# A change to a kernel

A Trainium2 kernel in Tile. Each change is traced through the code before it is run; then its result is given, and at the end why.

## The inputs

From the reference program:

~~~python
kernel_name = 'mk_adj_preln_d4_adj_128_7f21da'
~~~

The reference program's inputs, by name, type and shape:

~~~text
x: float32 [2708, 128]
adj: float32 [2708, 2708]
L0_gnn_weight: float32 [128, 128]
L0_gnn_att_src: float32 [1, 128]
L0_gnn_att_dst: float32 [1, 128]
L1_gnn_weight: float32 [128, 128]
L2_gnn_W_n: float32 [128, 128]
L2_gnn_b_n: float32 [128]
L2_gnn_W_c: float32 [128, 128]
L2_gnn_b_c: float32 [128]
L2_gnn_gamma: float32 [128]
L2_gnn_beta: float32 [128]
L3_gnn_W: float32 [128, 128]
L3_gnn_a: float32 [1, 256]
~~~

## The kernel

This version passes the check below. Parts that the changes do not touch are left out, as marked.

~~~python
from contextlib import ExitStack
import concourse.bass as bass
import concourse.tile as tile
from concourse import mybir
from concourse.masks import make_identity
from concourse._compat import with_exitstack
F32 = mybir.dt.float32
BF16 = mybir.dt.bfloat16
I32 = mybir.dt.int32
F32R = mybir.dt.float32r
AF = mybir.ActivationFunctionType
ALU = mybir.AluOpType
AX = mybir.AxisListType
@with_exitstack
def kernel_body(
    ctx: ExitStack,
    tc: tile.TileContext,
    x: bass.AP,
    adj: bass.AP,
    adj_t: bass.AP,
    w0: bass.AP,
    att_src: bass.AP,
# ... lines 23 to 33 left out
):
    nc = tc.nc
    P = 128
    N, D = x.shape
    assert D == P
    T = -(-N // P)
    TF = N // P
    NPAD = T * P
    TAIL = N - TF * P
    HALF = N // 2
    BW = 452
    CUTS = [0, BW, 2 * BW, HALF, HALF + BW, HALF + 2 * BW, N]
    BLK = list(zip(CUTS[:-1], CUTS[1:]))
    NB = len(BLK)
    NSTREAM, NKEEP = 4, 3
    E0 = [(c, min(c + 512, N)) for c in range(0, N, 512)]
    TILES = [range(c // P, min(c // P + 4, T)) for c, _ in E0]
    CUT = 3 * 512
    NLAST = 4
    def rows(t):
        return min(P, N - t * P)
    def fill(a, src, t):
        if rows(t) < P:
            nc.gpsimd.memset(a, 0.0)
        nc.sync.dma_start(a[: rows(t), :], src[t * P : t * P + rows(t), :])
        return a
    def cols(t):
        return slice(t * P, (t + 1) * P)
    def vcols(t):
        return slice(t * P, t * P + rows(t))
    dram = ctx.enter_context(tc.tile_pool(name="dram", bufs=1, space=bass.MemoryType.DRAM))
    const = ctx.enter_context(tc.tile_pool(name="const", bufs=1))
    big = ctx.enter_context(tc.tile_pool(name="big", bufs=1))
    small = ctx.enter_context(tc.tile_pool(name="small", bufs=2))
    stage = ctx.enter_context(tc.tile_pool(name="stage", bufs=4))
    ps_acc = ctx.enter_context(tc.tile_pool(name="ps_acc", bufs=1, space=bass.MemoryType.PSUM))
    ps = ctx.enter_context(tc.tile_pool(name="ps", bufs=2, space=bass.MemoryType.PSUM))
    def bank():
        return ps.tile([P, 512], F32, tag="bank", name="bank")
    def acc_bank(b):
        return ps_acc.tile([P, 512], F32, tag=f"acc{b}", name=f"acc{b}")
    xs = big.tile([P, T, D], F32, name="xs")
# ... lines 76 to 82 left out
    ident = const.tile([P, P], F32, name="ident")
    make_identity(nc, ident)
    ones = const.tile([P, P], F32, name="ones")
    nc.gpsimd.memset(ones, 1.0)
    neg_half = const.tile([P, T], F32, name="neg_half")
    nc.gpsimd.memset(neg_half, -0.5)
    def load(name, shape, src, queue):
        t = const.tile(shape, F32, name=name)
        queue.dma_start(t, src)
        return t
    def vectors(name, vs, queue):
        row = const.tile([len(vs), P], F32, name=name + "_r")
        for i, v in enumerate(vs):
            queue.dma_start(row[i : i + 1, :], v.rearrange("(o p) -> o p", o=1))
        p = bank()
        nc.tensor.transpose(p[:, : len(vs)], row, ident[: len(vs), : len(vs)])
        t = const.tile([P, len(vs)], F32, name=name)
        nc.vector.tensor_copy(t, p[:, : len(vs)])
        return t
    w0_sb = load("w0_sb", [P, P], w0, nc.scalar)
    att = vectors("att", (att_src[0], att_dst[0]), nc.scalar)
    def transposed(name, w):
        p = bank()
        nc.tensor.transpose(p[:, :P], w, ident)
        t = const.tile([P, P], F32, name=name)
        nc.vector.tensor_copy(t, p[:, :P])
        return t
    def with_scores(name, w_rhs, w_lhs, pair):
        e = const.tile([P, P + 2], F32, name=name)
        nc.vector.tensor_copy(e[:, :P], w_rhs)
        p = bank()
        nc.tensor.matmul(p[:, :2], w_lhs, pair, start=True, stop=True)
        nc.vector.tensor_copy(e[:, P:], p[:, :2])
        spread = const.tile([P, 2, P], F32, name=name + "_s")
        for i in range(2):
            nc.vector.tensor_copy(spread[:, i, :], e[:, P + i : P + i + 1].to_broadcast([P, P]))
        return e, spread
    w0_ext, w0_spread = with_scores("w0_ext", transposed("w0_t", w0_sb), w0_sb, att)
    hn = big.tile([P, T, D], F32, name="hn")
    hT = big.tile([P, NPAD], F32, name="hT")
    hs = big.tile([P, T, P + 2], F32, name="hs")
    yT = big.tile([P, NPAD], F32, name="yT")
    row_a = big.tile([P, NPAD], F32, name="row_a")
    row_b = big.tile([P, NPAD], F32, name="row_b")
    nc.gpsimd.memset(yT[:, N:], 0.0)
    def inv_sqrt(dst, src, add):
        n = src.shape[-1]
        s = small.tile([P, T], F32, tag="isq", name="isq")
        nc.vector.tensor_scalar_add(s[:, :n], src, add)
        nc.gpsimd.tensor_tensor(dst, s[:, :n], neg_half[:, :n], ALU.pow)
    st = big.tile([P, T, 6], F32, name="st")
    mv = big.tile([P, T, 2], F32, name="mv")
    rstd = big.tile([P, T], F32, name="rstd")
    shift = big.tile([P, T], F32, name="shift")
    def layernorm(b, dst, factor=None):
        ts = slice(TILES[b][0], TILES[b][-1] + 1)
# ... lines 139 to 145 left out
        for t in TILES[b]:
            nc.scalar.activation(
                dst[:, t, :], xs[:, t, :], AF.Relu, bias=shift[:, t : t + 1], scale=rstd[:, t : t + 1]
            )
    def turned(p, src, tiles, flat=None):
        for q, t in enumerate(tiles):
            nc.tensor.transpose(p[:, cols(q)], src[:, cols(t)] if flat else src[:, t, :], ident)
    def spans(b):
        lo = E0[b][0]
        return slice(lo, lo + len(TILES[b]) * P)
    def project(ext, t0, p):
        w = P + 2
        n = min(3, T - t0)
        for t in range(t0, t0 + n):
            nc.tensor.matmul(p[:, (t - t0) * w : (t - t0 + 1) * w], hT[:, cols(t)], ext, start=True, stop=True)
        nc.vector.tensor_copy(hs[:, t0 : t0 + n, :].rearrange("p t w -> p (t w)"), p[:, : n * w])
    def evacuate(b, dst, acc):
        lo, hi = E0[b]
        if b % 2:
            nc.vector.tensor_copy(dst[:, lo:hi], acc[:, : hi - lo])
        else:
            nc.scalar.copy(dst[:, lo:hi], acc[:, : hi - lo])
    def aggregate(stationary, moving, accs, start, stop, blocks=range(NB)):
        parts = stationary if isinstance(stationary, list) else [stationary]
        for b in blocks:
            lo, hi = E0[b]
            for i, w in enumerate(parts):
                nc.tensor.matmul(
                    accs[b][:, : hi - lo],
                    w,
                    moving[:, lo:hi],
                    start=start and i == 0,
                    stop=stop and i == len(parts) - 1,
                )
    def product(order, stationary, load, blocks, finish):
        accs = [acc_bank(b) for b in range(NB)]
        for i, t in enumerate(order[:-NLAST]):
            a = load(t)
            aggregate(stationary(t), a, accs, i == 0, False)
        last = [(t, load(t)) for t in order[-NLAST:]]
        for b in blocks:
            for t, a in last:
                aggregate(stationary(t), a, accs, False, t == order[-1], [b])
            finish(b, accs[b])
    with ExitStack() as stack:
        keep = stack.enter_context(tc.tile_pool(name="keep", bufs=1))
        stream = stack.enter_context(tc.tile_pool(name="stream", bufs=NSTREAM))
        ctx2 = stack.enter_context(ExitStack())
        kept = {}
        pools = [stream]
        edge_pool = tc.tile_pool(name="edge", bufs=3)
        edge = edge_pool.__enter__()
        def load_rows(src, t):
            if src is adj and t >= T - NKEEP:
                a = kept[t] = keep.tile([P, N], F32, tag=f"keep{t}", name=f"keep{t}")
            else:
                pool = pools[0]
                pools.append(pools.pop(0))
                a = pool.tile([P, N], F32, tag="a", name="a")
            return fill(a, src, t)
# ... lines 206 to 218 left out
        e_hi = const.tile([P, T], F32, name="e_hi")
        e_lo = const.tile([P, T], F32, name="e_lo")
        e_neg = const.tile([P, T], F32, name="e_neg")
# ... lines 222 to 224 left out
        pick = const.tile([P, len(E0), len(E0)], F32, name="pick")
# ... lines 226 to 228 left out
        deg = const.tile([P, T], F32, name="deg")
        nc.gpsimd.memset(deg, 0.0)
        accs = [acc_bank(b) for b in range(NB)]
        den = bank()
        ndone, held, waiting = 0, {}, []
        def degrees(t, a):
            row_sum = nc.scalar.activation(hT[:, :N], a, AF.Identity, accum_out=deg[:, t : t + 1])
            if t < 3:
                tc.keep_in_program_order(row_sum)
        for t in range(T):
# ... lines 239 to 241 left out
            for h, (h0, h1) in enumerate(((0, CUT), (CUT, N))):
                w = h1 - h0
                tau = edge.tile([P, w], F32, tag=f"tau{h}", name=f"tau{h}", bufs=3)
# ... lines 245 to 257 left out
                if t % 3 or t == TF:
                    for b in range(3 * h, 3 * h + 3):
# ... lines 260 to 267 left out
                        ndone += 1
            waiting.append((t, a))
            if t >= 3:
                degrees(*waiting.pop(0))
            if t == 6:
                w1_sb = load("w1_sb", [P, P], w1, nc.sync)
# ... lines 274 to 285 left out
        deg1 = const.tile([P, T], F32, name="deg1")
        nc.vector.tensor_scalar_add(deg1, deg, 1.0)
        dis = const.tile([P, T], F32, name="dis")
        inv_sqrt(dis, deg1, 1e-8)
        den_sb = small.tile([8, 512], F32, tag="den_sb", name="den_sb", bufs=1)
# ... lines 291 to 294 left out
        rden = small.tile([P, 4, 8], F32, tag="rden", name="rden", bufs=1)
# ... lines 296 to 309 left out
        more = ctx2.enter_context(tc.tile_pool(name="more", bufs=3))
        pools = [stream] * NSTREAM + [more] * 3
        rdeg = const.tile([P, T], F32, name="rdeg")
        nc.vector.scalar_tensor_tensor(rdeg, deg, 0.0, deg, ALU.is_equal, ALU.add)
        nc.vector.reciprocal(rdeg, rdeg)
        rdeg_d = dram.tile([NPAD], F32, name="rdeg_d")
        nc.scalar.dma_start(rdeg_d.rearrange("(t p) -> p t", p=P), rdeg)
        nc.scalar.dma_start(row_a[:, :N], rdeg_d[:N].partition_broadcast(P))
        def load_plus_one(t):
            a = load_rows(adj_t, t)
            r = rows(t)
            nc.vector.tensor_add(a[:r, vcols(t)], a[:r, vcols(t)], ident[:r, :r])
            return a
        h2 = hs[:, :, :P]
        def finish1(b, acc):
            evacuate(b, yT, acc)
            n = len(TILES[b])
            p = bank()
            o = stage.tile([P, 4, P], F32, tag="o", name="o", bufs=2)
            for q, t in enumerate(TILES[b]):
                nc.tensor.matmul(p[:, cols(q)], yT[:, cols(t)], w1_sb, start=True, stop=True)
            for q, t in enumerate(TILES[b]):
                nc.scalar.activation(o[:, q, :], p[:, cols(q)], AF.Relu, scale=dis[:, t : t + 1])
            ts = slice(TILES[b][0], TILES[b][-1] + 1)
            nc.vector.tensor_add(xs[:, ts, :], xs[:, ts, :], o[:, :n, :])
            layernorm(b, h2)
        product(list(range(T)), lambda t: hn[:, t, :], load_plus_one, [4, 5, 0, 1, 2, 3], finish1)
        bias = small.tile([P, 1], F32, tag="bias", name="bias")
        nc.vector.tensor_add(bias, vecs[:, 0:1], vecs[:, 1:2])
        st2 = small.tile([P, NB, 6], F32, tag="st2", name="st2", bufs=1)
        tot = small.tile([P, 8], F32, tag="tot", name="tot", bufs=1)
        turns = list(range(NB))
        low = const.tile([P, T], F32, name="low")
        nc.gpsimd.memset(low, 0.0)
        unchecked = []
        def low_bits(t, a):
            junk = (yT, row_b)[t % 2][:, :N]
            bits = junk.bitcast(I32)
            m = nc.vector.tensor_scalar(bits, a.bitcast(I32), 0xFFF, None, ALU.bitwise_and)
            n = nc.scalar.activation(junk, bits, AF.Identity, accum_out=low[:, t : t + 1])
            if len(unchecked) > 1:
                tc.keep_in_program_order(m)
                tc.keep_in_program_order(n)
        def load_with_turn(t):
            a = kept[t] if t in kept else load_rows(adj, t)
            unchecked.append((t, a))
            if 3 <= t < TF - 2 or t == TF:
                for _ in range(min(2, len(unchecked))):
                    low_bits(*unchecked.pop(0))
            if t not in kept and turns:
                b = turns.pop(0)
                p = bank()
                turned(p, h2, TILES[b])
                nc.vector.tensor_copy(hT[:, spans(b)], p[:, : len(TILES[b]) * P])
            return a
        def finish2(b, acc):
            lo, hi = E0[b]
            nc.vector.tensor_mul(yT[:, lo:hi], acc[:, : hi - lo], row_a[:, lo:hi])
            p = bank()
            nc.tensor.matmul(p[:, : hi - lo], wc_t, hT[:, lo:hi], start=True, stop=False)
            nc.tensor.matmul(p[:, : hi - lo], wn_t, yT[:, lo:hi], start=False, stop=True)
            nc.scalar.activation(row_b[:, lo:hi], p[:, : hi - lo], AF.Identity, bias=bias)
            nc.vector.bn_stats(st2[:, b, :], row_b[:, lo:hi])
        order2 = [TF - 2, TF - 1] + list(range(TF - 2)) + [TF]
        product(order2, lambda t: h2[:, t, :], load_with_turn, range(NB), finish2)
        assert not unchecked
        nc.vector.bn_aggr(tot[:, 0:2], st2)
        inv_sqrt(tot[:, 4:5], tot[:, 1:2], 1e-5)
        nc.vector.tensor_mul(tot[:, 5:6], vecs[:, 2:3], tot[:, 4:5])
        nc.vector.scalar_tensor_tensor(tot[:, 2:3], tot[:, 0:1], -1.0, tot[:, 5:6], ALU.mult, ALU.mult)
        nc.vector.tensor_add(tot[:, 6:7], tot[:, 2:3], vecs[:, 3:4])
    CH = P - 4
    NC = T
    NE = T
    NS = 2 * NE
    c_col, r_col = hs[:, :, P], hs[:, :, P + 1]
    xw_d = dram.tile([NPAD, D], F32, name="xw_d")
    pre_d = dram.tile([4 * NC, N], F32, name="pre_d")
    keepers = ctx.enter_context(tc.tile_pool(name="keepers", bufs=1))
    steps = ctx.enter_context(tc.tile_pool(name="steps", bufs=4))
    pools = [steps]
    def stream_rows(src, t):
        pool = pools[0]
        pools.append(pools.pop(0))
        return fill(pool.tile([P, N], F32, tag="rows", name="rows"), src, t)
    dflat = keepers.tile([P, max(2 * N, NS * P)], F32, name="dflat")
    dmat = dflat[:, : NS * P].rearrange("p (s q) -> p s q", q=P)
    xw_s = [keepers.tile([P, P], F32, name=f"xw{i}") for i in range(4)]
    xw_i = keepers.tile([P, NE], I32, name="xw_i")
    row_i = keepers.tile([P, NS], I32, name="row_i")
    pre_i = keepers.tile([P, NS], I32, name="pre_i")
    EVEN = CH // 16 * 16
    row_j = keepers.tile([16, NS], I32, name="row_j")
    c_rel = keepers.tile([P, NE], F32, name="c_rel")
    c_exp = keepers.tile([P, NE], F32, name="c_exp")
    r_exp = keepers.tile([P, T], F32, name="r_exp")
    flag = keepers.tile([1, 1], I32, name="flag")
    def gather(out, src, idx):
        return nc.gpsimd.indirect_dma_start(
            out=out,
            out_offset=None,
            in_=src,
            in_offset=bass.IndirectOffsetOnAxis(ap=idx, axis=0),
        )
    gathered_rows = [b[:, :N] for b in (hT, row_b, hs.rearrange("p t w -> p (t w)"), yT)]
    def high_bits(dst, src):
        nc.vector.tensor_scalar(dst.bitcast(I32), src.bitcast(I32), -4096, None, ALU.bitwise_and)
    def gather_rows(a, s):
        gather(a[:EVEN, :], adj_t[:, :], row_i[:EVEN, s : s + 1])
        return gather(a[EVEN:CH, :], adj_t[:, :], row_j[: CH - EVEN, s : s + 1])
    def fetch_xw(s):
        gather(xw_s[s % 4], xw_d[:, :], xw_i[:, s : s + 1])
    with tc.tile_pool(name="tab", bufs=1) as tab, tc.tile_pool(name="tabs", bufs=2) as tabs:
        def tt(name, shape, a, b, op, dtype=F32, tag=None):
            o = tab.tile(shape, dtype, tag=tag or name, name=name)
            nc.vector.tensor_tensor(o, a, b, op)
            return o
        def iota(name, shape, pattern, mult, base=0):
            o = const.tile(shape, F32, name=name)
            nc.gpsimd.iota(o, pattern, base=base, channel_multiplier=mult, allow_small_or_imprecise_dtypes=True)
            return o
        node = iota("node", [P, T], [[P, T]], 1)
        by_ch = iota("by_ch", [P, NC + 1], [[CH, NC + 1]], 0)
        by_p = iota("by_p", [P, NE + 1], [[P, NE + 1]], 0)
        lane = iota("lane", [P, P], [[1, P]], 0)
        part = iota("part", [P, 1], [[0, 1]], 1)
        tile_base = iota("tile_base", [P, T], [[P, T]], 0)
        valid = const.tile([P, T], F32, name="valid")
        nc.vector.tensor_scalar(valid, node, float(N), None, ALU.is_lt)
        far = const.tile([P, T], F32, name="far")
        nc.vector.tensor_scalar(far, valid, -1.0, 3.0e4, ALU.add, ALU.mult)
        ones_b = const.tile([P, P], BF16, name="ones_b")
        nc.vector.memset(ones_b, 1.0)
        before = const.tile([P, P], BF16, name="before")
        nc.vector.tensor_scalar(before, lane, part, None, ALU.is_gt)
        first = const.tile([P, P], F32, name="first")
        nc.vector.memset(first, 0.0)
        nc.vector.memset(first[0:1, :], 1.0)
        is_lo = const.tile([P, 1], F32, name="is_lo")
        is_hi = const.tile([P, 1], F32, name="is_hi")
        for o, m in ((0, is_lo), (1, is_hi)):
            nc.vector.tensor_scalar(m, part, float(CH + o), None, ALU.is_equal)
            two = const.tile([P, 1], F32, name=f"two{o}")
            nc.vector.tensor_scalar(two, part, float(CH + 2 + o), None, ALU.is_equal)
            nc.vector.tensor_add(m, m, two)
        slope_hi = const.tile([P, 1], F32, name="slope_hi")
        nc.vector.tensor_scalar(slope_hi, is_lo, -0.99, 1.0, ALU.mult, ALU.add)
        slope_lo = const.tile([P, 1], F32, name="slope_lo")
        nc.vector.tensor_scalar(slope_lo, is_hi, 0.99, 0.01, ALU.mult, ALU.add)
        tiny = const.tile([P, 1], F32, name="tiny")
        nc.vector.memset(tiny, 1e-18)
        r_of = tab.tile([P, T], F32, name="r_of")
        rowsum = tab.tile([P, T], F32, name="rowsum")
        nc.vector.memset(rowsum, 0.0)
        pick_b = const.tile([P, NB, NB], BF16, name="pick_b")
        nc.vector.tensor_copy(pick_b, pick)
        none_b = const.tile([P, NB], BF16, name="none_b")
# ... lines 467 to 472 left out
        for b in range(NB):
# ... lines 474 to 498 left out
            for c in range(new.start, new.stop, 3):
                m = min(3, new.stop - c)
                diag = tabs.tile([P, 4, P], F32, tag="diag", name="diag")
# ... lines 502 to 513 left out
        for c in range(0, T, 3):
            m = min(3, T - c)
            own = tabs.tile([P, 3, P], BF16, tag="own", name="own", bufs=1)
            tie = tabs.tile([P, 3, P], BF16, tag="tie", name="tie", bufs=1)
# ... lines 518 to 523 left out
            for q in range(m):
                t = c + q
                r = rows(t)
                if t:
                    bits = tabs.tile([P, N], BF16, tag="bits", name="bits")
# ... lines 529 to 534 left out
                    for k in range(NB):
                        x0, x1 = E0[k][0], min(E0[k][1], t * P)
                        if x1 > x0:
                            nc.tensor.matmul(
                                rk[:NB, : x1 - x0], pick_b[:r, k, :], bits[:r, x0:x1], start=False, stop=False
                            )
                o = (t % 4) * P
                nc.tensor.matmul(
                    rk[:NB, o : o + r], pick_b[:r, t // 4, :], own[:r, q, :r], start=False, stop=(t == T - 1)
                )
        rk_sb = tab.tile([8, 512], F32, name="rk_sb")
        nc.vector.tensor_copy(rk_sb[:NB], rk[:NB])
        p = bank()
        for q in range(4):
            nc.tensor.transpose(p[:, q * 8 : q * 8 + NB], rk_sb[:NB, cols(q)], ident[:NB, :NB])
        below = tab.tile([P, T], F32, name="below")
        nc.vector.tensor_sub(below, tile_base, rowsum)
        rank = tab.tile([P, T], F32, name="rank")
# ... lines 553 to 560 left out
        nc.vector.tensor_add(rank[:TAIL, TF:], below[:TAIL, TF:], counted[:TAIL, 5, TF - 20 : T - 20])
        negc = tt("negc", [P, T], far, c_col, ALU.subtract)
        nc.scalar.activation(r_exp, r_of, AF.Exp)
        r_low = tab.tile([P, T], F32, name="r_low")
        nc.scalar.activation(r_low, r_of, AF.Exp, scale=0.01)
        nc.vector.tensor_scalar_mul(row_a[:, :N], row_b[:, :N], -0.99)
        def over(x, n):
            return x[:, :, None].to_broadcast([P, T, n])
        def along(x, n):
            return x[:, None, :].to_broadcast([P, T, n])
        ge = tt("ge", [P, T, NC + 1], over(rank, NC + 1), along(by_ch, NC + 1), ALU.is_ge)
        wts = tab.tile([P, T, 2 * NC], F32, name="wts")
        lt = tt("lt", [P, T, NC], over(rank, NC), along(by_ch[:, :NC], NC), ALU.is_lt, tag="w3")
        nc.vector.tensor_mul(wts[:, :, :NC], lt, over(r_low, NC))
        nc.vector.tensor_mul(wts[:, :, NC:], ge[:, :, 1:], over(r_exp, NC))
        accs = [acc_bank(b) for b in range(3)]
        def sums(t):
            if t < NEARLY:
                a = early_rows[t]
                nc.sync.dma_start(a, adj_t[cols(t), :])
            else:
                a = stream_rows(adj_t, t)
            for b in range(3):
                for h in range(2):
                    lo, hi = BLK[b + 3 * h]
                    nc.tensor.matmul(
                        accs[b][64 * h : 64 * h + 2 * NC, : hi - lo],
                        wts[:, t, :],
                        a[:, lo:hi],
                        start=(t == 0),
                        stop=(t == T - 1),
                    )
        early_rows = [dflat[:, :N], dflat[:, N : 2 * N], hn.rearrange("p t d -> p (t d)")[:, :N], yT[:, :N]]
        NEARLY = len(early_rows)
        for t in range(NEARLY):
            sums(t)
        ohc = tt("ohc", [P, T, NC], ge[:, :, :NC], ge[:, :, 1:], ALU.subtract)
        nth = tab.tile([P, T], F32, name="nth")
        nc.vector.tensor_reduce(nth, ge[:, :, 1:NC], AX.X, ALU.add)
        slot = tab.tile([P, T], F32, name="slot")
        nc.vector.scalar_tensor_tensor(slot, nth, float(-CH), rank, ALU.mult, ALU.add)
        def pieces(name, x, n):
            out = []
            for i in range(n):
                h = tab.tile([P, T], BF16, name=f"{name}{i}")
                nc.vector.tensor_copy(h, x)
                out.append(h)
                if i < n - 1:
                    rest = tab.tile([P, T], F32, name=f"{name}r{i}")
                    nc.vector.tensor_sub(rest, x, h)
                    x = rest
            return out
        def placed(name, onehot, lanes, groups, p):
            w = len(sum(groups, [])) * NC
            hs_ = lanes[:, : T * P].rearrange("p (t q) -> p t q", q=P)
            nc.vector.tensor_tensor(hs_, along(lane, P), over(slot, P), ALU.is_equal)
            lo = 0 if name == "k" else 5 * NC * T
            rhs = row_b.bitcast(BF16)[:, lo : lo + T * w].rearrange("p (t s) -> p t s", s=w)
            for i, v in enumerate(sum(groups, [])):
                nc.vector.tensor_mul(rhs[:, :, i * NC : (i + 1) * NC], onehot, over(v, NC))
            for t in range(T):
                nc.tensor.matmul(p[:, :w], hs_[:, t, :], rhs[:, t, :], start=(t == 0), stop=(t == T - 1))
        def joined(dst, p, at, n):
            if n == 1:
                nc.vector.tensor_copy(dst, p[:, at * NC : (at + 1) * NC])
            else:
                nc.vector.tensor_reduce(
                    dst, p[:, at * NC : (at + n) * NC].rearrange("p (i b) -> p b i", b=NC), AX.X, ALU.add
                )
        node_v = tt("node_v", [P, T], node, valid, ALU.mult)
        node_p = pieces("node_p", node_v, 2)
        r_p = pieces("r_p", r_of, 3)
# ... lines 633 to 635 left out
        ktab = tab.tile([P, 2 * NC], F32, name="ktab")
# ... lines 637 to 640 left out
        edges = tab.tile([P, NC], F32, name="edges")
        nc.vector.tensor_copy(edges, p[:, :NC])
        gej = tab.tile([P, T, NC + 1], F32, name="gej")
# ... lines 644 to 650 left out
        many = tab.tile([P, NC], F32, name="many")
# ... lines 652 to 662 left out
        def row(name, n=NC):
            return tab.tile([P, n], F32, name=name)
        def square(x):
            return x[:, :, None].to_broadcast([P, NC, NC])
        def square_t(x):
            return x[:, None, :].to_broadcast([P, NC, NC])
        def gathered(name, m, x):
            v = tt("sq_v", [P, NC, NC], m, square_t(x), ALU.mult, tag="w3")
            o = row(name)
            nc.vector.tensor_reduce(o, v, AX.X, ALU.add)
            return o
        def sums_before(name, x):
            o = row(name)
            nc.vector.tensor_tensor_scan(o, ones[:, :NC], x, 0.0, ALU.mult, ALU.add)
            nc.vector.tensor_sub(o, o, x)
            return o
# ... lines 679 to 714 left out
        ahead = tt("ahead", [P, NC, NC], square(key), square_t(key), ALU.is_gt, tag="ohc")
# ... lines 716 to 738 left out
        at = row("at", T)
# ... lines 740 to 770 left out
        sel = yT[:, : NS * NC].rearrange("p (e h b) -> p e h b", h=2, b=NC)
        sel_v = yT[:, NS * NC : 2 * NS * NC].rearrange("p (e h b) -> p e h b", h=2, b=NC)
        nc.vector.tensor_tensor(sel[:, :, 1, :], square(lane[:, 1 : NE + 1]), square_t(order), ALU.is_equal)
        early = tt("early", [P, NE, NC], square(lane[:, :NE]), square_t(order), ALU.is_ge, tag="w3")
        nc.vector.tensor_mul(early, early, square_t(n_own))
        at_e = row("at_e")
        nc.vector.tensor_reduce(at_e, early, AX.X, ALU.add)
        nc.vector.scalar_tensor_tensor(at_e, lane[:, :NE], float(P), at_e, ALU.mult, ALU.subtract)
        row_end = row("row_end")
        nc.vector.tensor_scalar(t_key, inrow, -1.0, -far_down, ALU.add, ALU.mult)
        nc.vector.tensor_add(row_beg, row_beg, t_key)
        nc.vector.tensor_add(row_end, row_beg, many)
# ... lines 783 to 785 left out
        def pick(name, x):
            nc.vector.tensor_mul(sel_v, sel, x[:, None, None, :].to_broadcast([P, NE, 2, NC]))
            o = tab.tile([P, NE, 2], F32, name=name)
            nc.vector.tensor_reduce(o, sel_v, AX.X, ALU.add)
            return o
        nc.vector.tensor_copy(row_i, pick("row_f", ktab[:, NC:]).rearrange("p e h -> p (e h)"))
        nc.scalar.dma_start(row_j[: CH - EVEN, :], row_i[EVEN:CH, :])
        chunk = pick("chunk", lane[:, :NC])
        up = tab.tile([P, 1], F32, name="up")
# ... lines 795 to 797 left out
        second = tab.tile([P, NE], F32, name="second")
# ... lines 799 to 801 left out
        c_two = tab.tile([P, NE, 2], F32, name="c_two")
        gone = row("gone")
        nc.vector.tensor_mul(gone, c_tab, second)
        nc.vector.tensor_sub(c_two[:, :, 0], c_tab, gone)
        nc.vector.scalar_tensor_tensor(c_two[:, :, 0], second, -3.0e4, c_two[:, :, 0], ALU.mult, ALU.add)
        nc.vector.tensor_scalar(second, second, -1.0, 3.0e4, ALU.add, ALU.mult)
        nc.vector.tensor_add(c_two[:, :, 1], gone, second)
        c_two = c_two.rearrange("p e h -> p (e h)")
        for h in range(2):
            gather_rows(gathered_rows[h], h)
        r_hi = row("r_hi", NS)
        nc.vector.tensor_scalar(r_hi, r_step, slope_hi, None, ALU.mult)
        r_lo = row("r_lo", NS)
        nc.vector.tensor_scalar(r_lo, r_step, slope_lo, None, ALU.mult)
        FIRST = 28
        def densities(s0):
            n = min(4, NS - s0)
            diag = tabs.tile([P, 4, P], F32, tag="diag", name="diag")
            z = dmat[:, s0 : s0 + n, :]
            lower = tabs.tile([P, 4, P], F32, tag="lower", name="lower", bufs=1)
            nc.vector.tensor_tensor(
                diag[:, :n],
                ident[:, None, :].to_broadcast([P, n, P]),
                c_two[:, s0 : s0 + n, None].to_broadcast([P, n, P]),
                ALU.mult,
            )
            p = bank()
            nc.tensor.matmul(
                p[:, : n * P], ones, diag[:, :n].rearrange("p s q -> p (s q)"), start=True, stop=True
            )
            for q in range(n):
                s = s0 + q
                nc.scalar.activation(z[:, q, :], p[:, cols(q)], AF.Exp, bias=r_hi[:, s : s + 1], scale=slope_hi)
                nc.scalar.activation(lower[:, q, :], p[:, cols(q)], AF.Exp, bias=r_lo[:, s : s + 1], scale=slope_lo)
            nc.vector.tensor_max(z, z, lower[:, :n])
        for s0 in range(0, FIRST, 4):
            densities(s0)
        low_all = tab.tile([P, 1], F32, name="low_all")
        nc.vector.tensor_reduce(low_all, low, AX.X, ALU.add)
        p = acc_bank(4)
        nc.tensor.matmul(p[:1, :1], low_all, ones[:, 0:1], start=True, stop=True)
        flag_f = tab.tile([1, 1], F32, name="flag_f")
        nc.vector.tensor_scalar(flag_f, p[:1, :1], 0.0, None, ALU.is_gt)
        nc.vector.tensor_copy(flag, flag_f)
        for t in range(NEARLY, T):
            sums(t)
        for s0 in range(FIRST, NS, 4):
            densities(s0)
        flat = hn.rearrange("p t d -> p (t d)")
        pre_hi = yT[:, :HALF]
        pre_lo = yT[:, HALF : 2 * HALF]
        with tc.high_priority():
            for b in range(3):
                lo, hi = BLK[b]
                nc.scalar.copy(flat[: 2 * NC, lo:hi], accs[b][: 2 * NC, : hi - lo])
                nc.vector.tensor_copy(flat[64 : 64 + 2 * NC, lo:hi], accs[b][64 : 64 + 2 * NC, : hi - lo])
                w = 64 + 2 * NC
                high_bits(pre_hi[:w, lo:hi], flat[:w, lo:hi])
                nc.vector.tensor_sub(pre_lo[:w, lo:hi], flat[:w, lo:hi], pre_hi[:w, lo:hi])
            for o, part_sb in ((0, pre_hi), (2 * NC, pre_lo)):
                for h, queue in enumerate((nc.sync, nc.scalar)):
                    queue.dma_start(
                        pre_d[o : o + 2 * NC, h * HALF : (h + 1) * HALF], part_sb[64 * h : 64 * h + 2 * NC, :HALF]
                    )
    def fetch(s, a=None):
        a = gathered_rows[s % 4] if a is None else a
        if s >= 2:
            one = gather_rows(a, s)
            if s < 4:
                tc.keep_in_program_order(one)
        gather(a[CH:, :], pre_d[:, :], pre_i[: P - CH, s : s + 1])
        return a
    ahead = {s: fetch(s) for s in range(4)}
    def rest(exact, stack3):
        rows_of = dict(ahead)
        accs = [acc_bank(b) for b in range(NB)]
        done = {}
        def spread_values(s):
            xw, e = done.pop(s)
            for b, (lo, hi) in enumerate(E0):
                m = nc.tensor.matmul(accs[b][:, : hi - lo], xw, e[:, lo:hi], start=(s == 0), stop=(s == NE - 1))
                tc.keep_in_program_order(m)
        def halved(a):
            r = steps.tile([P, N], F32R, tag="rows", name="rows")
            tc.keep_in_program_order(nc.vector.tensor_copy(r, a))
            return r
        with tc.tile_pool(name="att", bufs=2) as attp:
            terms = {}
            def prepare(s, h):
                if s >= NE:
                    return
                q = 2 * s + h
                if not exact:
                    a = rows_of.pop(q) if q in rows_of else fetch(q)
                    terms.setdefault(s, []).append((dmat[:, q, :], a))
                    return
                if q in rows_of:
                    r = halved(rows_of.pop(q))
                else:
                    r = fetch(q, steps.tile([P, N], F32R, tag="rows", name="rows"))
                d_hi = attp.tile([P, P], F32R, tag=f"d_hi{h}", name="d_hi")
                d_lo = attp.tile([P, P], F32R, tag=f"d_lo{h}", name="d_lo")
                tc.keep_in_program_order(nc.vector.tensor_copy(d_hi, dmat[:, q, :]))
                tc.keep_in_program_order(nc.vector.tensor_sub(d_lo, dmat[:, q, :], d_hi))
                terms.setdefault(s, []).extend([(d_hi, r), (d_lo, r)])
            for h in range(2):
                prepare(0, h)
            for s in range(NE):
                if s >= 3:
                    fetch_xw(s)
                xw = xw_s[s % 4]
                tc.keep_in_program_order(nc.vector.tensor_scalar_mul(xw, xw, c_exp[:, s : s + 1]))
                e = attp.tile([P, N], F32, tag="e", name="e")
                ln = attp.tile([P, N], F32, tag="ln", name="ln", bufs=1)
                tc.keep_in_program_order(
                    nc.vector.tensor_scalar(e, row_a[:, :N], c_rel[:, s : s + 1], 0.0, ALU.add, ALU.max)
                )
                prepare(s + 1, 0)
                products = terms.pop(s)
                beg = 0
                for b, (lo, hi) in enumerate(E0):
                    num = bank()
                    for i, (d, a) in enumerate(products):
                        m = nc.tensor.matmul(
                            num[:, : hi - lo], d, a[:, lo:hi], start=(i == 0), stop=(i == len(products) - 1)
                        )
                        tc.keep_in_program_order(m)
                    nc.scalar.activation(ln[:, lo:hi], num[:, : hi - lo], AF.Ln, bias=tiny)
                    if b in (2, 4, 5):
                        tc.keep_in_program_order(nc.vector.tensor_sub(e[:, beg:hi], e[:, beg:hi], ln[:, beg:hi]))
                        beg = hi
                prepare(s + 1, 1)
                nc.scalar.activation(e, e, AF.Exp)
                again = attp.tile([P, 1], F32, tag="again", name="again")
                tc.keep_in_program_order(nc.scalar.activation(again, tiny, AF.Ln))
                done[s] = (xw, e)
                if s:
                    spread_values(s - 1)
            spread_values(NE - 1)
        scale = small.tile([P, T], F32, tag="scale", name="scale")
        nc.vector.scalar_tensor_tensor(scale, deg, 0.0, r_exp, ALU.not_equal, ALU.mult)
        if exact:
            split = stack3.enter_context(tc.tile_pool(name="split", bufs=1))
            y_hi = split.tile([P, T, D], F32R, name="y_hi")
            y_lo = split.tile([P, T, D], F32R, name="y_lo")
        for b in range(NB):
            evacuate(b, yT, accs[b])
            p = bank()
            turned(p, yT, TILES[b], True)
            for q, t in enumerate(TILES[b]):
                nc.vector.tensor_scalar_mul(hn[:, t, :], p[:, cols(q)], scale[:, t : t + 1])
            if exact:
                ts = slice(TILES[b][0], TILES[b][-1] + 1)
                nc.vector.tensor_copy(y_hi[:, ts, :], hn[:, ts, :])
                nc.vector.tensor_sub(y_lo[:, ts, :], hn[:, ts, :], y_hi[:, ts, :])
        def finish3(b, acc):
            evacuate(b, yT, acc)
            p = bank()
            turned(p, yT, TILES[b], True)
            t0 = TILES[b][0]
            f = len([t for t in TILES[b] if t < TF])
            nc.vector.tensor_add(
                xs[:, t0 : t0 + f, :].rearrange("p t d -> p (t d)"),
                xs[:, t0 : t0 + f, :].rearrange("p t d -> p (t d)"),
                p[:, : f * P],
            )
            nc.sync.dma_start(
                out[t0 * P : (t0 + f) * P, :].rearrange("(t p) d -> p t d", p=P), xs[:, t0 : t0 + f, :]
            )
            if f < len(TILES[b]):
                nc.vector.tensor_add(xs[:TAIL, TF, :], xs[:TAIL, TF, :], p[:TAIL, cols(f)])
                nc.sync.dma_start(out[TF * P :, :], xs[:TAIL, TF, :])
        def y_of(t):
            return [y_hi[:, t, :], y_lo[:, t, :]] if exact else [hn[:, t, :]]
        with tc.tile_pool(name="late", bufs=1 if exact else 3) as late:
            pools[:] = [steps] * 4 + [late] * 3
            spare = gathered_rows[:3]
            def load_halved(t):
                a = spare[t % 4] if t % 4 < 3 else late.tile([P, N], F32, tag="rows", name="rows")
                return halved(fill(a, adj_t, t))
            product(
                list(range(T)),
                y_of,
                load_halved if exact else lambda t: stream_rows(adj_t, t),
                range(NB),
                finish3,
            )
    some_low = nc.values_load(flag[0:1, 0:1], min_val=0, max_val=1, skip_runtime_bounds_check_because="0 or 1")
    with tc.If(some_low > 0) as general:
        with ExitStack() as s3:
            rest(False, s3)
    with general.Else():
        with ExitStack() as s3:
            rest(True, s3)
_INS = [
    "x", "adj", "adj_t", "L0_gnn_weight", "L0_gnn_att_src", "L0_gnn_att_dst", "L1_gnn_weight", "L2_gnn_W_n",
    "L2_gnn_b_n", "L2_gnn_W_c", "L2_gnn_b_c", "L2_gnn_gamma", "L2_gnn_beta", "L3_gnn_W", "L3_gnn_a",
]
_OUTS = [((2708, 128), "float32")]
def kernel(**inputs):
    import numpy as _np
    import concourse.bacc as _bacc
    import concourse.tile as _tile
    from concourse import mybir as _mybir
    from concourse.bass_utils import run_bass_kernel_spmd as _run
    nc = _bacc.Bacc("TRN2", target_bir_lowering=False, num_devices=1)
    inputs = dict(inputs, adj_t=_np.asarray(inputs["adj"]).T)
    arrays, args = {}, []
    for name in _INS:
        a = _np.ascontiguousarray(inputs[name])
        arrays[f"in_{name}_dram"] = a
        args.append(nc.dram_tensor(f"in_{name}_dram", a.shape, _mybir.dt.from_np(a.dtype), kind="ExternalInput").ap())
    for i, (shape, dtype) in enumerate(_OUTS):
        dt = _mybir.dt.from_np(_np.dtype(dtype))
        args.append(nc.dram_tensor(f"out_{i}_dram", shape, dt, kind="ExternalOutput").ap())
    with _tile.TileContext(nc) as tc:
        kernel_body(tc, *args)
    r = _run(nc, [arrays], core_ids=[0])
    got = tuple(r.results[0][f"out_{i}_dram"] for i in range(len(_OUTS)))
    return got[0]
~~~

## The check

Each version is built for the chip and then run in the instruction-level simulator with its race detector on. The run must end, and the outputs must be finite and agree with the reference within bounds. A version can fail by a data race, a semaphore race, a deadlock, NaN or inf, wrong values, a read of memory that it has not written, or a refusal by the build. The simulator fills memory that was never written with NaN and refuses most reads of bytes that still belong to an earlier tile. Tile gives a tile its slot at its first write; tiles of one tag take their slots in the order in which the code first writes them, while other ready work may be reordered; a deadlock over slots is found when the kernel is built. The race detector takes semaphore waits and drains, with what follows from them, as order. Queue order serves between TensorE's matmuls and transposes, except in the row-tile case below; on another engine it does not order a compute instruction's write after an earlier compute instruction's read, whatever the distance. It also counts as data races, when nothing orders them, two engines on one PSUM bank and 32-partition quadrant, reads included; two matmuls from different row tiles of one tiling mode into one bank and quadrant; and two Pool instructions in which different Q7 cores both read or both write the same 16 partitions, the cores being counted from each operand's start partition. A wait on an engine's compute instruction covers its earlier compute instructions. Most reads of SBUF or PSUM bytes last written under another tensor's name are refused, padding included.

## Change 1, to the kernel above

~~~diff
--- before.py
+++ after.py
@@ -387,11 +387,6 @@
     pre_d = dram.tile([4 * NC, N], F32, name="pre_d")
     keepers = ctx.enter_context(tc.tile_pool(name="keepers", bufs=1))
     steps = ctx.enter_context(tc.tile_pool(name="steps", bufs=4))
-    pools = [steps]
-    def stream_rows(src, t):
-        pool = pools[0]
-        pools.append(pools.pop(0))
-        return fill(pool.tile([P, N], F32, tag="rows", name="rows"), src, t)
     dflat = keepers.tile([P, max(2 * N, NS * P)], F32, name="dflat")
     dmat = dflat[:, : NS * P].rearrange("p (s q) -> p s q", q=P)
     xw_s = [keepers.tile([P, P], F32, name=f"xw{i}") for i in range(4)]
@@ -411,12 +406,13 @@
             in_=src,
             in_offset=bass.IndirectOffsetOnAxis(ap=idx, axis=0),
         )
-    gathered_rows = [b[:, :N] for b in (hT, row_b, hs.rearrange("p t w -> p (t w)"), yT)]
+    regained = [b[:, :N] for b in (hT, row_b, hs.rearrange("p t w -> p (t w)"), yT)]
     def high_bits(dst, src):
         nc.vector.tensor_scalar(dst.bitcast(I32), src.bitcast(I32), -4096, None, ALU.bitwise_and)
     def gather_rows(a, s):
         gather(a[:EVEN, :], adj_t[:, :], row_i[:EVEN, s : s + 1])
-        return gather(a[EVEN:CH, :], adj_t[:, :], row_j[: CH - EVEN, s : s + 1])
+        gather(a[EVEN:CH, :], adj_t[:, :], row_j[: CH - EVEN, s : s + 1])
+        return a
     def fetch_xw(s):
         gather(xw_s[s % 4], xw_d[:, :], xw_i[:, s : s + 1])
     with tc.tile_pool(name="tab", bufs=1) as tab, tc.tile_pool(name="tabs", bufs=2) as tabs:
@@ -575,23 +571,27 @@
         nc.vector.tensor_mul(wts[:, :, NC:], ge[:, :, 1:], over(r_exp, NC))
         accs = [acc_bank(b) for b in range(3)]
         def sums(t):
+            r = rows(t)
             if t < NEARLY:
                 a = early_rows[t]
-                nc.sync.dma_start(a, adj_t[cols(t), :])
+            elif t in LATER:
+                a = regained[LATER[t]]
             else:
-                a = stream_rows(adj_t, t)
+                a = steps.tile([P, N], F32, tag="rows", name="rows")
+            nc.sync.dma_start(a[:r, :], adj_t[t * P : t * P + r, :])
             for b in range(3):
                 for h in range(2):
                     lo, hi = BLK[b + 3 * h]
                     nc.tensor.matmul(
                         accs[b][64 * h : 64 * h + 2 * NC, : hi - lo],
-                        wts[:, t, :],
-                        a[:, lo:hi],
+                        wts[:r, t, :],
+                        a[:r, lo:hi],
                         start=(t == 0),
                         stop=(t == T - 1),
                     )
         early_rows = [dflat[:, :N], dflat[:, N : 2 * N], hn.rearrange("p t d -> p (t d)")[:, :N], yT[:, :N]]
         NEARLY = len(early_rows)
+        LATER = {NEARLY + 4: 2, T - 3: 0, T - 2: 1}
         for t in range(NEARLY):
             sums(t)
         ohc = tt("ohc", [P, T, NC], ge[:, :, :NC], ge[:, :, 1:], ALU.subtract)
@@ -807,8 +807,6 @@
         nc.vector.tensor_scalar(second, second, -1.0, 3.0e4, ALU.add, ALU.mult)
         nc.vector.tensor_add(c_two[:, :, 1], gone, second)
         c_two = c_two.rearrange("p e h -> p (e h)")
-        for h in range(2):
-            gather_rows(gathered_rows[h], h)
         r_hi = row("r_hi", NS)
         nc.vector.tensor_scalar(r_hi, r_step, slope_hi, None, ALU.mult)
         r_lo = row("r_lo", NS)
@@ -845,6 +843,8 @@
         nc.vector.tensor_copy(flag, flag_f)
         for t in range(NEARLY, T):
             sums(t)
+        for q in range(3):
+            gather_rows(regained[q], q)
         for s0 in range(FIRST, NS, 4):
             densities(s0)
         flat = hn.rearrange("p t d -> p (t d)")
@@ -863,17 +863,15 @@
                     queue.dma_start(
                         pre_d[o : o + 2 * NC, h * HALF : (h + 1) * HALF], part_sb[64 * h : 64 * h + 2 * NC, :HALF]
                     )
-    def fetch(s, a=None):
-        a = gathered_rows[s % 4] if a is None else a
-        if s >= 2:
-            one = gather_rows(a, s)
-            if s < 4:
-                tc.keep_in_program_order(one)
+    def carry(s, a):
         gather(a[CH:, :], pre_d[:, :], pre_i[: P - CH, s : s + 1])
         return a
-    ahead = {s: fetch(s) for s in range(4)}
+    def fetch(q):
+        return carry(q, gather_rows(regained[q % 4], q))
+    fetched = {q: carry(q, regained[q]) for q in range(3)}
+    fetched[3] = fetch(3)
     def rest(exact, stack3):
-        rows_of = dict(ahead)
+        rows_of = dict(fetched)
         accs = [acc_bank(b) for b in range(NB)]
         done = {}
         def spread_values(s):
@@ -881,34 +879,33 @@
             for b, (lo, hi) in enumerate(E0):
                 m = nc.tensor.matmul(accs[b][:, : hi - lo], xw, e[:, lo:hi], start=(s == 0), stop=(s == NE - 1))
                 tc.keep_in_program_order(m)
-        def halved(a):
-            r = steps.tile([P, N], F32R, tag="rows", name="rows")
-            tc.keep_in_program_order(nc.vector.tensor_copy(r, a))
-            return r
         with tc.tile_pool(name="att", bufs=2) as attp:
             terms = {}
-            def prepare(s, h):
-                if s >= NE:
-                    return
-                q = 2 * s + h
-                if not exact:
-                    a = rows_of.pop(q) if q in rows_of else fetch(q)
-                    terms.setdefault(s, []).append((dmat[:, q, :], a))
-                    return
-                if q in rows_of:
-                    r = halved(rows_of.pop(q))
-                else:
-                    r = fetch(q, steps.tile([P, N], F32R, tag="rows", name="rows"))
-                d_hi = attp.tile([P, P], F32R, tag=f"d_hi{h}", name="d_hi")
-                d_lo = attp.tile([P, P], F32R, tag=f"d_lo{h}", name="d_lo")
+            def fetch_step(s):
+                for q in (2 * s, 2 * s + 1):
+                    if s < NE and q not in rows_of:
+                        rows_of[q] = fetch(q)
+            def halved(q):
+                a = rows_of.pop(q)
+                r = steps.tile([P, N], F32R, tag="rows", name="rows")
+                m = nc.scalar.copy(r, a) if q % 2 else nc.vector.tensor_copy(r, a)
+                tc.keep_in_program_order(m)
+                return r
+            def densities_of(q):
+                d_hi = attp.tile([P, P], F32R, tag=f"d_hi{q % 2}", name="d_hi")
+                d_lo = attp.tile([P, P], F32R, tag=f"d_lo{q % 2}", name="d_lo")
                 tc.keep_in_program_order(nc.vector.tensor_copy(d_hi, dmat[:, q, :]))
                 tc.keep_in_program_order(nc.vector.tensor_sub(d_lo, dmat[:, q, :], d_hi))
-                terms.setdefault(s, []).extend([(d_hi, r), (d_lo, r)])
-            for h in range(2):
-                prepare(0, h)
+                return [d_hi, d_lo]
+            nc.scalar.preload_act_table_set("natural_log_exp_and_others")
+            if exact:
+                moving = {q: halved(q) for q in range(2)}
+                weights = {q: densities_of(q) for q in range(2)}
             for s in range(NE):
                 if s >= 3:
                     fetch_xw(s)
+                if exact:
+                    fetch_step(s + 2)
                 xw = xw_s[s % 4]
                 tc.keep_in_program_order(nc.vector.tensor_scalar_mul(xw, xw, c_exp[:, s : s + 1]))
                 e = attp.tile([P, N], F32, tag="e", name="e")
@@ -916,8 +913,13 @@
                 tc.keep_in_program_order(
                     nc.vector.tensor_scalar(e, row_a[:, :N], c_rel[:, s : s + 1], 0.0, ALU.add, ALU.max)
                 )
-                prepare(s + 1, 0)
-                products = terms.pop(s)
+                halves = (2 * s, 2 * s + 1)
+                if exact:
+                    products = [(d, moving[q]) for q in halves for d in weights[q]]
+                    if s + 1 < NE:
+                        weights = {q + 2: densities_of(q + 2) for q in halves}
+                else:
+                    products = [(dmat[:, q, :], rows_of.pop(q)) for q in halves]
                 beg = 0
                 for b, (lo, hi) in enumerate(E0):
                     num = bank()
@@ -926,14 +928,17 @@
                             num[:, : hi - lo], d, a[:, lo:hi], start=(i == 0), stop=(i == len(products) - 1)
                         )
                         tc.keep_in_program_order(m)
-                    nc.scalar.activation(ln[:, lo:hi], num[:, : hi - lo], AF.Ln, bias=tiny)
+                    tc.keep_in_program_order(
+                        nc.scalar.activation(ln[:, lo:hi], num[:, : hi - lo], AF.Ln, bias=tiny)
+                    )
                     if b in (2, 4, 5):
                         tc.keep_in_program_order(nc.vector.tensor_sub(e[:, beg:hi], e[:, beg:hi], ln[:, beg:hi]))
                         beg = hi
-                prepare(s + 1, 1)
-                nc.scalar.activation(e, e, AF.Exp)
-                again = attp.tile([P, 1], F32, tag="again", name="again")
-                tc.keep_in_program_order(nc.scalar.activation(again, tiny, AF.Ln))
+                if not exact:
+                    fetch_step(s + 2)
+                elif s + 1 < NE:
+                    moving = {q + 2: halved(q + 2) for q in halves}
+                tc.keep_in_program_order(nc.scalar.activation(e, e, AF.Exp))
                 done[s] = (xw, e)
                 if s:
                     spread_values(s - 1)
@@ -943,17 +948,18 @@
         if exact:
             split = stack3.enter_context(tc.tile_pool(name="split", bufs=1))
             y_hi = split.tile([P, T, D], F32R, name="y_hi")
-            y_lo = split.tile([P, T, D], F32R, name="y_lo")
+            y_lo = big.tile([P, T, D], F32R, tag="hn", name="y_lo")
         for b in range(NB):
             evacuate(b, yT, accs[b])
             p = bank()
             turned(p, yT, TILES[b], True)
             for q, t in enumerate(TILES[b]):
-                nc.vector.tensor_scalar_mul(hn[:, t, :], p[:, cols(q)], scale[:, t : t + 1])
-            if exact:
-                ts = slice(TILES[b][0], TILES[b][-1] + 1)
-                nc.vector.tensor_copy(y_hi[:, ts, :], hn[:, ts, :])
-                nc.vector.tensor_sub(y_lo[:, ts, :], hn[:, ts, :], y_hi[:, ts, :])
+                y, by = p[:, cols(q)], scale[:, t : t + 1]
+                if exact:
+                    nc.vector.tensor_scalar_mul(y_hi[:, t, :], y, by)
+                    nc.vector.scalar_tensor_tensor(y_lo[:, t, :], y, by, y_hi[:, t, :], ALU.mult, ALU.subtract)
+                else:
+                    nc.vector.tensor_scalar_mul(hn[:, t, :], y, by)
         def finish3(b, acc):
             evacuate(b, yT, acc)
             p = bank()
@@ -973,19 +979,18 @@
                 nc.sync.dma_start(out[TF * P :, :], xs[:TAIL, TF, :])
         def y_of(t):
             return [y_hi[:, t, :], y_lo[:, t, :]] if exact else [hn[:, t, :]]
-        with tc.tile_pool(name="late", bufs=1 if exact else 3) as late:
-            pools[:] = [steps] * 4 + [late] * 3
-            spare = gathered_rows[:3]
-            def load_halved(t):
-                a = spare[t % 4] if t % 4 < 3 else late.tile([P, N], F32, tag="rows", name="rows")
-                return halved(fill(a, adj_t, t))
-            product(
-                list(range(T)),
-                y_of,
-                load_halved if exact else lambda t: stream_rows(adj_t, t),
-                range(NB),
-                finish3,
-            )
+        with tc.tile_pool(name="late", bufs=2) as late:
+            def load_rows(t):
+                if exact:
+                    a = regained[t % 5] if t % 5 < 3 else late.tile([P, N], F32, tag="rows", name="rows")
+                    r = steps.tile([P, N], F32R, tag="rows", name="rows")
+                    tc.keep_in_program_order(nc.vector.tensor_copy(r, fill(a, adj_t, t)))
+                    return r
+                if t % 8 < 3:
+                    return fill(regained[t % 8], adj_t, t)
+                pool = late if t % 8 == 3 else steps
+                return fill(pool.tile([P, N], F32, tag="rows", name="rows"), adj_t, t)
+            product(list(range(T)), y_of, load_rows, range(NB), finish3)
     some_low = nc.values_load(flag[0:1, 0:1], min_val=0, max_val=1, skip_runtime_bounds_check_because="0 or 1")
     with tc.If(some_low > 0) as general:
         with ExitStack() as s3:
~~~

### Trace

1. Hunks in order. N=2708, T=22, TF=21, TAIL=20, NC=NE=22, NS=44, CH=124, EVEN=112.
- `pools`/`stream_rows` removed (pool `steps`, tag "rows", 4 slots).
- `gathered_rows` renamed `regained` (hT, row_b, flat hs, yT); `gather_rows` returns the buffer.
- `sums`: loads `a[:r]`, contracts over r rows; t=8, 19, 20 load into hs, hT, row_b through `LATER`.
- Gathers q=0,1 move behind `sums`, q=2 joins them.
- `fetch` split into `carry` and `fetch`; one `keep_in_program_order` on a gather goes.
- `rest`: new `halved` (F32R "rows", ScalarE for odd q), `densities_of` (tags d_hi0/1, d_lo0/1), `fetch_step`, a table preload; `again` removed; Ln and Exp kept in program order.
- `y_lo` becomes a tile of `big` with tag "hn", written from PSUM.
- `late` gets bufs=2; new `load_rows` for the last `product`.

2. `sums` shapes. t=21: r=20, `wts[:20, 21, :]` and `a[:20, lo:hi]` both start at partition 0, output 44 partitions at 0 or 64. The removed memset zeroed rows 20..127, and those rows are no longer read. Each h group lies in its own quadrants (0-1 and 2-3), with `start` at t=0 only.

3. Are the `LATER` buffers dead? t=8 overwrites hs[:, :2708]. `c_col, r_col = hs[:, :, P], hs[:, :, P + 1]` live there. The printed reader is `negc = tt(..., far, c_col, ...)`, traced before `sums`. t=19 overwrites hT, t=20 row_b. row_b holds the `rhs` of `placed` and is read by `tensor_scalar_mul(row_a[:, :N], row_b[:, :N], -0.99)`; both come before `for t in range(NEARLY, T)`. Between the old position of the q=0,1 gathers into hT/row_b and the new writes, only `densities` and the flag code are printed, and none reads hT, row_b or hs. After `sums` nothing printed reads the old hs contents. All are the same tiles, so Tile draws the write-after-read waits. Lines 467-770 are partly left out.

4. Gathers q=0..2 write partitions 0..123 after the matmuls of t=19, 20, 8 read them. `carry` writes 124..127 from `pre_d` after the four stores into it. `fetched[3]` goes to yT, after `pre_hi`/`pre_lo` were stored from yT. Every buffer is fully written over [128, 2708] before use.

5. Exact branch, buffer rotation. Before the loop `halved(0)`, `halved(1)` pop q=0,1. s=0: `fetch_step(2)` gathers q=4,5 into regained[0],[1], already copied out; at the end `halved(2)`, `halved(3)`. s=1: q=6,7 into regained[2],[3], copied at the end of s=0. s=10: q=24,25 into [0],[1], whose q=20,21 were copied at the end of s=9. s=19: q=42,43; s=20: `fetch_step(22)` does nothing, `halved(42)`, `halved(43)`; s=21 uses them. No overwrite precedes its reader.

6. Exact branch, slots. "rows" has 4 slots: two live for step s, two new at the end of s, which wait on the release of step s-1's pair, whose matmuls are earlier. `products` is built before `weights` is rebound, so step s uses its own d tiles. d_hi0 has 2 slots: q+2 is written while q is live, and it waits on step s-1's matmuls, which needed only earlier VectorE and ScalarE work. `e` (2 slots) at s waits on `spread_values(s-2)`, traced in step s-1 behind its `num` matmuls; those wait on Ln of step s-1, which precede in the ScalarE order. `ln` (1 slot) waits on the `tensor_sub` of step s-1. No cycle appears.

7. Non-exact branch. s=0 pops q=0,1, then `fetch_step(2)` gathers q=4,5 into [0],[1] after this step's matmuls in program order. s=1 pops 2,3, fetches 6,7. s=21 pops 42,43, fetched at s=19. Indices agree.

8. ScalarE additions. `nc.scalar.copy(r, a)` writes an F32R SBUF tile from F32; the Trainium skill does not say ScalarE refuses that output dtype, so this stays a build risk. The preloaded set: the Trainium skill, "ScalarE: Activation LUTs", states that `natural_log_exp_and_others` holds both exp and ln and that copy is in every set. The removed `again` wrote a tile nobody read. `halved(q)` for q=1,3 reads row_b and yT, both gathered.

9. y_hi/y_lo values. `y_hi = y*by` rounded to F32R, `y_lo = y*by - y_hi`. The `scalar_tensor_tensor` has one PSUM tensor input, one SBUF input and an SBUF pointer scalar, all at partition 0; the Trainium skill, "PSUM — Partial Sum Buffer", allows one PSUM tensor input on VectorE. All 22 tiles are written, since `TILES[5]` is 20,21. For t=21 the transpose reads yT[:, 2688:2816], and columns 2708.. were zeroed by `memset(yT[:, N:], 0.0)`; `pre_lo` ends at 2708 and `sel_v` at 1936. The values are sound.

10. The slot of `y_lo`. `big = tc.tile_pool(name="big", bufs=1)`, and `hn = big.tile([P, T, D], F32, name="hn")` has the default tag "hn". So tag "hn" has one slot, and `y_lo = big.tile(..., tag="hn")` can be first written only after `hn` is released. The release follows all accessors of `hn`. Who is last? The If branch `rest(False, s3)` writes `hn[:, t, :]` in `tensor_scalar_mul` and reads it as the stationary operand through `y_of` in the final `product`. `y_lo` is written in the Else branch, `rest(True, s3)`. `hn` was allocated outside the If and is accessed inside the If body, while the new tile is needed inside the Else body. An If/Else is scheduled as one unit that outside instructions cannot enter. A release of the outer tile `hn` that depends on the If-body accessors can come only after the unit, while the first `scalar_tensor_tensor(y_lo[:, 0, :], ...)` inside the unit needs the slot. The final Else `product` needs `y_lo`, so the unit cannot end. No printed line releases `hn` before `tc.If`. This is a slot cycle; the exact wording of the builder's report is not shown.

11. Last `product`. Exact: t%5<3 uses regained[0..2], else `late`; each is copied at once to "rows". `last` holds t=18..21, four "rows" tiles in four slots, after t=14..17 are released by their `aggregate`. Non-exact: t=18 regained[2] (flat hs), t=19 `late`, t=20, 21 `steps`; `finish3` writes yT and xs only, none of these. `fill` zeroes t=21 before the 20-row load. Space: exact `late` grows by 10832 bytes while `split` shrinks by 11264; non-exact `late` shrinks.

12. Weighing. The data paths of steps 2-7, 9 and 11 close. Step 10 is independent of schedule and input: both branches are built, and the single "hn" slot is wanted inside the conditional unit that still uses `hn`. It ranks first and is met at build time as a deadlock over slots. Below it rank a plain build refusal (the same tag sharing, the F32R ScalarE copy, or the preload call). The forecast is a slot deadlock.

Verdict before the run: it deadlocks (chance of passing: 30 in 100).

### Result

The version deadlocked.

~~~text
DeadlockException: Deadlock detected!
Tile bank_6338 (needed by I-6339, InstMatmult from kernel.py::152) is waiting for a slot of tag 'bank' (without tag= or offset=, a tile's tag is its name) of pool 'ps' (bufs=2); all of that tag's slots are held by bank_6310, bank_6324.
Tile y_lo_6308 (needed by I-6316, InstTensorScalarPtr from kernel.py::960) is waiting for a slot of tag 'hn' of pool 'big' (bufs=1); all of that tag's slots are held by hn_114.
Tile rows_6518 (needed by I-6520, InstDMACopy from kernel.py::58) is waiting for a slot of tag 'rows' (without tag= or offset=, a tile's tag is its name) of pool 'late' (bufs=2); all of that tag's slots are held by rows_6441, rows_6457.
If the tiles on a line above must be live at the same time, raise bufs= for their tag or give some of them another tag.
  line 1022, in kernel: with _tile.TileContext(nc) as tc:
~~~

## Trying a fix

Step 10 found this fault: its single "hn" slot is the message's tag 'hn' of pool 'big' (bufs=1), held by hn_114 and wanted by y_lo_6308. The lines for bank_6338 and rows_6518 likely follow from it. A repair gives `y_lo` its own bytes, with `late` cut to pay for them.

~~~diff
--- before.py
+++ after.py
@@ -949,5 +949,5 @@
             split = stack3.enter_context(tc.tile_pool(name="split", bufs=1))
             y_hi = split.tile([P, T, D], F32R, name="y_hi")
-            y_lo = big.tile([P, T, D], F32R, tag="hn", name="y_lo")
+            y_lo = split.tile([P, T, D], F32R, name="y_lo")
         for b in range(NB):
             evacuate(b, yT, accs[b])
@@ -980,5 +980,5 @@
         def y_of(t):
             return [y_hi[:, t, :], y_lo[:, t, :]] if exact else [hn[:, t, :]]
-        with tc.tile_pool(name="late", bufs=2) as late:
+        with tc.tile_pool(name="late", bufs=1 if exact else 2) as late:
             def load_rows(t):
                 if exact:
~~~

`y_lo` no longer waits for `hn`. In the exact branch `split` plus `late` take 22528 + 10832 bytes per partition, as in the passing kernel, so space should hold. With one `late` slot, t=3 and t=4 use it in turn; each tile is freed by its copy into "rows", so no cycle forms. The remaining risk is a fault the deadlock hid: the F32R copy on ScalarE, the preload call, or a race around the `regained` buffers. Chance of passing: 77 in 100.

The patched version passed the check.

The pass bears out that `y_lo` had to be kept off the slot of `hn`; nothing was run on a chip. The patch cures the fault for the check: the wait of `y_lo` for the slot of `hn` disappears, with no order added around `y_lo`. It gives up the reuse of `hn`'s bytes and the second `late` slot of the exact branch, so a later load there waits for an earlier copy. No run tested the `late` line alone, so its need is not proven.

## Why change 1 failed

The deciding rule is in the message: a tile of a tag waits while all the slots of that tag are held. `hn` comes from outside the conditional, and the If branch still writes it and reads it through `y_of`; the Else branch has no printed access to it. Before the change `y_lo` lay in `split`, under its own name as tag, so it never waited for the slot of `hn`.

On a chip. The build stops while the instructions are being ordered, so no program exists and nothing reaches a chip.

The trace in hindsight. The forecast was right. Step 10 decided it and reached the real cause. Its claim that the release "can come only after the unit" was inferred; the message confirms only that the slot was still held.

A false phrase, in step 11: "`finish3` writes yT and xs only". It also writes a `bank()` tile and `out`; neither is a row buffer, so the conclusion stands.

Another is in step 3: "only `densities` and the flag code are printed" leaves out the `r_hi` and `r_lo` lines and the `sums` calls before t=19. The `r_hi` and `r_lo` lines name none of the three buffers, and each `sums` loads the rows that it reads, so the conclusion stands.

Step 3 rested on left-out lines for the readers of `c_col` and `r_col`. The F32R `nc.scalar.copy` and the table preload, doubted in steps 8 and 12, stayed as they were in the patched version, so the build accepts them. The preload is traced in both branches, but the copy is only in the exact one, and no message shows which branch the simulator took; that the simulator ran the copy is not shown.

To carry over. When a change gives a new tile the tag of an existing tile to save space, and that tag has no spare slot (here `bufs=1`), find the old tile's last access. If the old tile is already used before a `tc.If`/`Else`, its last access lies inside one branch and the new tile is written in the other branch, expect the slot to be still held.
